# A change to a kernel

A Trainium2 kernel in raw Bass for eight cores. Each change is traced through the code before it is run; then its result is given, and at the end why.

## The inputs

From the reference program:

~~~python
kernel_name = 'mk_macaron_d2_jaxref_r8_9ea596'
~~~

The reference program's inputs, by name, type and shape, before any split over the cores:

~~~text
L0_attn_x: float32 [32, 256, 128]
L0_attn_w_qkv: float32 [384, 128]
L0_attn_w_proj: float32 [128, 128]
L0_attn_b_proj: float32 [128]
L0_ffn_W_r: float32 [128, 128]
L0_ffn_W_k: float32 [128, 128]
L0_ffn_W_v: float32 [128, 128]
L0_ffn_mu_r: float32 [128]
L0_ffn_mu_k: float32 [128]
L1_attn_W_qkv: float32 [128, 3072]
L1_attn_b_qkv: float32 [3072]
L1_attn_W_out: float32 [1024, 128]
L1_attn_b_out: float32 [128]
L1_ffn_weight: float32 [128, 128]
L1_ffn_alpha: float32 [1]
L1_ffn_bias: float32 [128]
~~~

## The kernel

This version passes the check below. Parts that the changes do not touch are left out, as marked.

~~~python
from contextlib import ExitStack
import numpy as np
import concourse.bass as bass
import concourse.mybir as mybir
from concourse.bass_utils import run_bass_kernel_spmd
F32 = mybir.dt.float32
F32R = mybir.dt.float32r
ALU = mybir.AluOpType
ACT = mybir.ActivationFunctionType
AX_X = mybir.AxisListType.X
CORES = 8
BATCH, S, C = 32, 256, 128
NB = BATCH // CORES
P = 128
J = S // P
H, D = 16, 64
HD = H * D
PAIRS = H // 2
# ... lines 19 to 21 left out
VW = 96
# ... lines 23 to 28 left out
HOP, CHAIN = 0.43, 0.36
AGAIN = 3.3
# ... lines 31 to 36 left out
def wait(eng, sem, value):
    if value > 0:
        eng.wait_ge(sem, value)
class Pair:
    def __init__(self, n):
        self.n = n
        self.b, self.pr = divmod(n, PAIRS)
        self.slot = n % 2
# ... lines 45 to 47 left out
    def exists(self):
        return 0 <= self.n < NB * PAIRS
def macaron_kernel(nc, x_in, w_qkv0, w_proj0, b_proj0, W_r, W_k, W_v, mu_r, mu_k,
                   W_qkv1, b_qkv1, W_out1, b_out1, w_tern, alpha, bias_tern, pos_t, x_out):
    ctx = ExitStack()
    with ctx:
        def sb(name, shape, dt=F32):
            return ctx.enter_context(nc.sbuf_tensor(name, shape, dt))
        def sem(name):
            return ctx.enter_context(nc.semaphore(name))
        def sems(prefix, names):
            return {n: sem(f"{prefix}_{n}") for n in names.split()}
        x = sb("x", [P, NB, J, C])
        ident, ones = sb("ident", [P, P]), sb("ones", [P, P])
# ... lines 62 to 66 left out
        FR, FK, FV, WQ, WK, WV, WP, TW = range(8)
# ... lines 68 to 79 left out
        WORK = 8 * S
        work = sb("work", [P, NB, WORK])
        def tile(at, count):
            return work[:, :, at * S:(at + count) * S]
# ... lines 84 to 89 left out
        wout = sb("wout", [P, PAIRS, C])
        bqkv = sb("bqkv", [P, 3, PAIRS])
        bqk = bqkv[:, 0:2]
        bv_row = sb("bv_row", [1, C])
        pos = sb("pos", [P, S])
        x_hi, x_lo = sb("x_hi", [P, NB, S], F32R), sb("x_lo", [P, NB, S], F32R)
        qk_parts = sb("qk_parts", [P, 2, 4, PAIRS, S], F32R)
        q_twice, k_ones = qk_parts[:, :, 0], qk_parts[:, :, 1]
        k_parts, q_rest = qk_parts[:, :, 2], qk_parts[:, :, 3]
        k_sum = sb("k_sum", [P, 2, S])
        v1 = sb("v1", [P, J, H, VW])
        nm1 = sb("nm1", [P, 2, 2 * J])
        m_rows = sb("m_rows", [2 * J, 2, P], F32R)
        p1 = sb("p1", [P, 2, 2, J, S])
        rden1 = sb("rden1", [P, 2, 2, J])
        outputs = sb("outputs", [P, 4 * HD])
        o1 = outputs[:, 0:J * HD].rearrange("p (j h d) -> p j h d", j=J, h=H)
        o1T = outputs[:, J * HD:J * HD + PAIRS * S].rearrange("p (i t) -> p i t", i=PAIRS)
        w1_raw = outputs[:, 0:3 * HD]
        banks = [ctx.enter_context(nc.psum_tensor(f"bank{i}", [P, 512], F32)) for i in range(8)]
        def halves(b, w=C):
            return banks[b][:, 0:J * w].rearrange("p (j c) -> p j c", j=J)
# ... lines 112 to 125 left out
        def setup_sync(sp):
# ... lines 127 to 140 left out
            for half in range(2):
                sp.dma_start(pos[half * D:(half + 1) * D, :], pos_t).then_inc(u["attn1_b_loaded"], 16)
# ... lines 143 to 146 left out
            for par, row in ((0, D), (1, 0)):
                sp.dma_start(k_ones[row:row + 1, par].bitcast(F32).rearrange("o i (h c) -> o (i h) c", c=P),
                             ones[0:PAIRS * J, :]).then_inc(u["ones_rows"], 16)
# ... lines 150 to 153 left out
        def setup_pool(pool):
            pool.memset(ident[:, :], 0.0).then_inc(u["ident_zeroed"], 1)
            pool.wait_ge(u["ident_zeroed"], 1)
            pool.affine_select(out=ident[:, :], in_=ident[:, :], compare_op=ALU.not_equal, fill=1.0, base=0,
# ... lines 158 to 162 left out
        def zeros_pool(par):
            def run(pool):
                pool.memset(k_ones[:, par].bitcast(F32), 0.0).then_inc(u["attn1_zeroed"], 1)
            return run
        def setup_pe(pe):
            for _ in range(WARM_UP):
                pe.transpose(banks[MU_BANK][:, 0:P], ident[:, :], ident[:, :])
            pe.wait_ge(u["ffn_w_loaded"], 16 * 5)
            pe.transpose(banks[MU_BANK][:, 0:2], mu_rows[:, :], ident[0:2, 0:2]).then_inc(u["mu_ready"], 1)
            pe.transpose(banks[FR_BANK][:, 0:P], w_raw[:, FR, :], ident[:, :]).then_inc(u["ffn_wT_ready"], 1)
            for i, k in enumerate((FK, FV)):
                mm = pe.transpose(banks[FKV_BANK][:, i * P:(i + 1) * P], w_raw[:, k, :], ident[:, :])
            mm.then_inc(u["ffn_wT_ready"], 1)
        def zeros_dve(dve):
            dve.memset(q_rest[:, 0].bitcast(F32), 0.0).then_inc(u["attn1_zeroed"], 1)
        def zeros_act(act):
            act.wait_ge(u["consts_ready"], N_CONSTS)
            act.activation(q_rest[:, 1].rearrange("p i (h c) -> p (i h) c", c=P),
                           ones[:, :].unsqueeze(1).to_broadcast([P, PAIRS * J, P]), ACT.Copy,
                           scale=0.0).then_inc(u["attn1_zeroed"], 1)
        def setup_dve(dve):
            dve.wait_ge(u["mu_ready"], 1)
            dve.tensor_copy(mu[:, 0:2], banks[MU_BANK][:, 0:2]).then_inc(u["mu_ready"], 1)
            dve.tensor_scalar(mu[:, 2:4], banks[MU_BANK][:, 0:2], -1.0, 1.0, ALU.mult, ALU.add).then_inc(u["mu_ready"], 1)
            dve.wait_ge(u["mu_ready"], 3)
            dve.wait_ge(u["ffn_wT_ready"], 1)
            for out, share in ((wT[:, FR, :], mu[:, 0:1]), (wr_prev[:, :], mu[:, 2:3])):
                dve.tensor_scalar(out, banks[FR_BANK][:, 0:P], share, None, ALU.mult).then_inc(u["ffn_w_ready"], 1)
        def setup_act(act):
            act.wait_ge(u["mu_ready"], 3)
            act.wait_ge(u["ffn_wT_ready"], 2)
            for out, share in ((wT[:, FK, :], mu[:, 1:2]), (wk_prev[:, :], mu[:, 3:4])):
                act.activation(out, banks[FKV_BANK][:, 0:P], ACT.Copy, scale=share).then_inc(u["ffn_w_ready"], 1)
            act.activation(wT[:, FV, :], banks[FKV_BANK][:, P:2 * P], ACT.Copy, scale=0.25).then_inc(u["ffn_w_ready"], 1)
        N_FFN_W = 5
        def late_setup_pe(pe):
            pe.wait_ge(u["attn0_w_loaded"], 16 * 2)
            pe.matmul(banks[ATTN0_BANK][:, 0:P], w_raw[:, WQ, :], w_raw[:, WK, :], start=True, stop=True)
            for i, k in enumerate((WV, WP)):
                mm = pe.transpose(banks[ATTN0_BANK][:, (i + 1) * P:(i + 2) * P], w_raw[:, k, :], ident[:, :])
            mm.then_inc(u["attn0_wT_ready"], 1)
            pe.wait_ge(u["mu_ready"], 3)
            pe.wait_ge(u["tern_w_loaded"], 16 * 2)
            pe.transpose(banks[TERN_BANK][:, 0:P], w_raw[:, TW, :], ident[:, :]).then_inc(u["tern_wT_ready"], 1)
            pe.wait_ge(u["tern_abs"], 1)
            pe.matmul(banks[TERN_BANK][:, P:P + 1], ones[:, :], tern[:, 0:1], start=True, stop=True
                      ).then_inc(u["tern_sum"], 1)
        def late_setup_act(act):
            at = banks[ATTN0_BANK]
            act.wait_ge(u["attn0_wT_ready"], 1)
            act.activation(w_A[:, :], at[:, 0:P], ACT.Copy, scale=ATTN0_SCALE).then_inc(u["attn0_w_ready"], 1)
            act.copy(wT[:, WV:WP + 1, :].rearrange("p k c -> p (k c)"), at[:, P:3 * P]).then_inc(u["attn0_w_ready"], 1)
        def tern_abs_dve(dve):
            dve.wait_ge(u["tern_w_loaded"], 16 * 2)
            dve.tensor_reduce(tern[:, 0:1], w_raw[:, TW, :], AX_X, ALU.add,
                              apply_absolute_value=True).then_inc(u["tern_abs"], 1)
        def late_setup_dve(dve):
            at = banks[TERN_BANK]
# ... lines 221 to 245 left out
        def w1_hi_act(i):
            def run(act):
                cols, (hi, _) = w1_piece(i)
                act.wait_ge(u["attn1_w_loaded"], 16)
                act.copy(hi, w1_raw[:, cols]).then_inc(u["w1_hi"], 1)
# ... lines 251 to 257 left out
        def v_ones_pool(pool):
            pool.memset(v1[:, :, :, D:VW], 1.0).then_inc(u["v_ones"], 1)
        def bqkv_pe(pe):
            pe.wait_ge(u["ffn_w_ready"], N_FFN_W)
            pe.wait_ge(u["attn1_b_loaded"], 16 * 4)
            pe.transpose(banks[BQKV_BANK][:, 0:3 * PAIRS], bqkv_rows[:, :],
                         ident[0:3 * PAIRS, 0:3 * PAIRS]).then_inc(u["bqkv_T_ready"], 1)
        def bqkv_act(act):
            act.wait_ge(u["bqkv_T_ready"], 1)
            act.copy(bqkv[:, :, :].rearrange("p z i -> p (z i)"),
                     banks[BQKV_BANK][:, 0:3 * PAIRS]).then_inc(u["bqk_ready"], 1)
        def bv_row_pe(pe):
            pe.wait_ge(u["bqk_ready"], 1)
            for i in range(PAIRS):
                mm = pe.matmul(banks[BQKV_BANK][0:1, P:2 * P], bqkv[:, 2, i:i + 1], wout[:, i, :],
                               start=(i == 0), stop=(i == PAIRS - 1))
            mm.then_inc(u["bv_row_ready"], 1)
        def bv_row_act(act):
            act.wait_ge(u["bv_row_ready"], 1)
            act.copy(bv_row[:, :], banks[BQKV_BANK][0:1, P:2 * P]).then_inc(u["bv_row_copied"], 1)
        def bout_pe(pe):
            pe.wait_ge(u["bv_row_copied"], 1)
            pe.matmul(banks[BQKV_BANK][:, P:2 * P], ones[0:1, :], bv_row[:, :], start=True, stop=True
                      ).then_inc(u["bv_rows_ready"], 1)
        def bout_dve(dve):
            dve.wait_ge(u["bias_loaded"], 16 * 3)
            dve.wait_ge(u["bv_rows_ready"], 1)
            dve.tensor_tensor(bout_b[:, :], bout_b[:, :], banks[BQKV_BANK][:, P:2 * P],
                              ALU.add).then_inc(u["bout_ready"], 1)
        LN = "stats moments var_ready rstd xn_ready t_ready"
        LN_PLAN = (("dve", "stats", 0.4), ("dve", "moments", 0.15), ("pool", "deviation", 0.96),
                   ("dve", "normalise", 0.51), ("pe", "turn", 0.22))
# ... lines 290 to 311 left out
        def turn_tokens(pe, q, s, out):
            for j in range(J):
                pe.wait_ge(q["xn_ready"], J * s + j + 1)
                mm = pe.transpose(out[:, j, :], xn[:, s, j, :], ident[:, :])
            mm.then_inc(q["t_ready"], 1)
        def bank_a(s):
            return banks[2 * s][:, 0:S]
        def bank_b(s):
            return banks[2 * s + 1][:, 0:S]
        def ffn_layer(q, before):
            first = before is None
            PLAN = LN_PLAN + (("act", "turned", 0.27), ("pe", "keys", 0.85), ("pe", "gates", 0.85, SIDE),
                              ("act", "relu", 0.27), ("act", "square", 0.31), ("act", "gate", 0.27, SIDE),
                              ("pe", "values", 0.43), ("dve", "branch", 0.34), ("dve", "update", 0.34))
            def pe(eng, step, s):
                if step == "turn":
# ... lines 328 to 330 left out
                elif step == "keys":
# ... lines 332 to 334 left out
                    eng.matmul(bank_a(s), wT[:, FK, :], xT[:, s, 1:1 + S], start=True, stop=False)
                    eng.matmul(bank_a(s), wk_prev[:, :], xT[:, s, 0:S], start=False, stop=True).then_inc(q["k_ready"], 1)
                elif step == "gates":
# ... lines 338 to 341 left out
                    for j in range(J):
                        eng.matmul(two(bank_b(s))[:, j, :], xT[:, s, 1 + j::J], wT[:, FR, :], start=True, stop=False)
                        mm = eng.matmul(two(bank_b(s))[:, j, :], xT[:, s, j:S:J], wr_prev[:, :], start=False, stop=True)
                    mm.then_inc(q["r_ready"], 1)
                elif step == "values":
                    eng.wait_ge(q["kact_ready"], s + 1)
                    for j in range(J):
                        mm = eng.matmul(two(bank_a(s))[:, j, :], kact[:, s, j::J], wT[:, FV, :], start=True, stop=True)
                    mm.then_inc(q["kv_ready"], 1)
            def act(eng, step, s):
                if step == "turned":
                    eng.wait_ge(q["t_ready"], s + 1)
                    eng.copy(in_order(xT[:, s, 1:1 + S]), two(bank_a(s))).then_inc(q["xT_ready"], 1)
# ... lines 355 to 363 left out
            def dve(eng, step, s):
                if step == "stats":
                    if not first:
                        eng.wait_ge(before["updated"], s + 1)
# ... lines 368 to 374 left out
                elif step == "normalise":
# ... lines 376 to 383 left out
                elif step == "update":
                    eng.wait_ge(q["branch_ready"], s + 1)
                    eng.tensor_tensor(x_flat[:, s, :], x_flat[:, s, :], branch[:, s, :],
                                      ALU.add).then_inc(q["updated"], 1)
# ... lines 388 to 390 left out
        def attn0_layer(q, before):
            PLAN = LN_PLAN + BIAS_PLAN + (
                ("act", "turned", 0.27), ("pe", "queries", 0.43), ("pe", "values", 0.43, SIDE), ("act", "queries", 0.27),
                ("act", "values", 0.27, SIDE), ("pe", "scores", 0.85), ("dve", "maxima", 0.6), ("act", "exp", 0.9),
                ("pe", "turn probs", 0.43), ("act", "turned probs", 0.48), ("dve", "denominators", 0.1, SIDE),
                ("pe", "weigh", 0.85), ("act", "divide", 0.32), ("pe", "project", 0.43), ("dve", "update", 0.34))
            def pe(eng, step, s):
                A, B = 2 * s, 2 * s + 1
                if step == "turn":
                    turn_tokens(eng, q, s, two(bank_a(s)))
                elif step == "queries":
# ... lines 402 to 404 left out
                    eng.matmul(bank_b(s), w_A[:, :], xT[:, s, 1:1 + S], start=True, stop=True).then_inc(q["xA_ready"], 1)
                elif step == "values":
                    for c in range(J):
                        mm = eng.matmul(two(bank_a(s))[:, c, :], xT[:, s, 1 + c * P:1 + (c + 1) * P], wT[:, WV, :],
                                        start=True, stop=True)
                    mm.then_inc(q["v_ready"], 1)
                elif step == "scores":
                    eng.wait_ge(q["xA_copied"], s + 1)
                    for j in range(J):
                        mm = eng.matmul(halves(B, S)[:, j, :], xA[:, s, j * P:(j + 1) * P], xT[:, s, 1:1 + S],
                                        start=True, stop=True)
                    mm.then_inc(q["s_ready"], 1)
                elif step == "turn probs":
                    eng.wait_ge(q["v_copied"], s + 1)
                    for j in range(J):
                        eng.wait_ge(q["exp_ready"], J * s + j + 1)
                        for c in range(J):
                            mm = eng.transpose(halves(A, S)[:, c, j * P:(j + 1) * P],
                                               prob[:, s, j * S + c * P:j * S + (c + 1) * P], ident[:, :])
                    mm.then_inc(q["pT_ready"], 1)
                elif step == "weigh":
                    eng.wait_ge(q["pT_copied"], s + 1)
                    for j in range(J):
                        for c in range(J):
                            mm = eng.matmul(two(bank_b(s))[:, j, :], probT[:, s, c * S + j * P:c * S + (j + 1) * P],
                                            v0[:, s, c * P:(c + 1) * P], start=(c == 0), stop=(c == J - 1))
                    mm.then_inc(q["o_ready"], 1)
                elif step == "project":
                    eng.wait_ge(q["o_copied"], J * (s + 1))
                    for j in range(J):
                        mm = eng.matmul(two(bank_b(s))[:, j, :], orow[:, s, j * C:(j + 1) * C], wT[:, WP, :],
                                        start=True, stop=True)
                    mm.then_inc(q["y_ready"], 1)
            def act(eng, step, s):
                A, B = 2 * s, 2 * s + 1
                if step == "turned":
                    eng.wait_ge(q["t_ready"], s + 1)
                    eng.copy(in_order(xT[:, s, 1:1 + S]), two(bank_a(s))).then_inc(q["xT_ready"], 1)
                elif step == "queries":
                    eng.wait_ge(q["xA_ready"], s + 1)
                    eng.copy(xA[:, s, :], bank_b(s)).then_inc(q["xA_copied"], 1)
                elif step == "values":
                    eng.wait_ge(q["v_ready"], s + 1)
                    eng.copy(v0[:, s, :], bank_a(s)).then_inc(q["v_copied"], 1)
                elif step == "exp":
                    eng.wait_ge(q["max_ready"], s + 1)
                    for j in range(J):
                        eng.activation(prob[:, s, j * S:(j + 1) * S], halves(B, S)[:, j, :], ACT.Exp,
                                       bias=nmax0[:, s, j:j + 1],
                                       accum_out=den0[:, s, j:j + 1]).then_inc(q["exp_ready"], 1)
                elif step == "turned probs":
                    eng.wait_ge(q["pT_ready"], s + 1)
                    eng.copy(probT[:, s, :], banks[A][:, :]).then_inc(q["pT_copied"], 1)
                elif step == "divide":
                    eng.wait_ge(q["den_ready"], s + 1)
                    eng.wait_ge(q["o_ready"], s + 1)
                    for j in range(J):
                        eng.activation(two(orow[:, s, :])[:, j], two(bank_b(s))[:, j], ACT.Copy,
                                       scale=rden0[:, s, j:j + 1]).then_inc(q["o_copied"], 1)
            def dve(eng, step, s):
                if step == "stats":
                    eng.wait_ge(before["updated"], s + 1)
# ... lines 467 to 469 left out
                elif step == "normalise":
                    ln_normalise(eng, q, s)
                elif step == "maxima":
                    eng.wait_ge(q["s_ready"], s + 1)
                    eng.tensor_reduce(nmax0[:, s, :], halves(2 * s + 1, S), AX_X, ALU.max,
                                      negate=True).then_inc(q["max_ready"], 1)
                elif step == "denominators":
                    eng.wait_ge(q["exp_ready"], J * (s + 1))
                    eng.reciprocal(rden0[:, s, :], den0[:, s, :]).then_inc(q["den_ready"], 1)
                elif step == "update":
                    eng.wait_ge(q["y_ready"], s + 1)
                    eng.wait_ge(q["bias_added"], s + 1)
                    eng.tensor_tensor(x_flat[:, s, :], x_flat[:, s, :], bank_b(s), ALU.add).then_inc(q["updated"], 1)
# ... lines 483 to 490 left out
        def tern_layer(q, before):
            PLAN = LN_PLAN + BIAS_PLAN + (("act", "turned", 0.27), ("pe", "project", 0.43), ("dve", "update", 0.34))
            def pe(eng, step, s):
                if step == "turn":
                    turn_tokens(eng, q, s, two(bank_a(s)))
                elif step == "project":
# ... lines 497 to 499 left out
                    for j in range(J):
                        mm = eng.matmul(two(bank_b(s))[:, j, :], xT[:, s, 1 + j * P:1 + (j + 1) * P], wT[:, TW, :],
                                        start=True, stop=True)
                    mm.then_inc(q["y_ready"], 1)
            def act(eng, step, s):
                eng.wait_ge(q["t_ready"], s + 1)
                eng.copy(xT[:, s, 1:1 + S], bank_a(s)).then_inc(q["xT_ready"], 1)
            def dve(eng, step, s):
                if step == "stats":
                    eng.wait_ge(before["updated"], s + 1)
# ... lines 510 to 512 left out
                elif step == "normalise":
                    ln_normalise(eng, q, s)
                elif step == "update":
                    eng.wait_ge(q["y_ready"], s + 1)
                    eng.wait_ge(q["bias_added"], s + 1)
                    eng.tensor_tensor(x_flat[:, s, :], x_flat[:, s, :], bank_b(s), ALU.add).then_inc(q["updated"], 1)
# ... lines 519 to 526 left out
        def split_layer(q, before):
# ... lines 528 to 530 left out
            def act(eng, step, s):
                eng.wait_ge(q["t_ready"], s + 1)
                eng.copy(x_hi[:, s, :], bank_a(s)).then_inc(q["x_hi_ready"], 1)
            def dve(eng, step, s):
                if step == "stats":
                    eng.wait_ge(before["updated"], s + 1)
# ... lines 537 to 539 left out
                elif step == "normalise":
                    ln_normalise(eng, q, s)
                elif step == "low":
                    eng.wait_ge(q["x_hi_ready"], s + 1)
                    eng.tensor_tensor(x_lo[:, s, :], bank_a(s), x_hi[:, s, :].bitcast(F32),
                                      ALU.subtract).then_inc(q["x_lo_ready"], 1)
# ... lines 546 to 553 left out
        FFN = LN + " xT_ready k_ready r_ready relu_ready gate_ready kact_ready kv_ready branch_ready updated"
        f_a, f_c = sems("fa", FFN), sems("fc", FFN)
        a_b = sems("ab", LN + " bias_added xT_ready xA_ready v_ready xA_copied v_copied s_ready "
                              "max_ready exp_ready pT_ready pT_copied den_ready o_ready o_copied y_ready updated")
        t_d = sems("td", LN + " bias_added xT_ready y_ready updated")
        s_e = sems("se", LN + " bias_added x_hi_ready x_lo_ready")
        t_f = sems("tf", LN + " bias_added xT_ready y_ready updated")
        layer_sems = (f_a, a_b, f_c, t_d, s_e)
        layers = (ffn_layer(f_a, None), attn0_layer(a_b, f_a), ffn_layer(f_c, a_b), tern_layer(t_d, f_c),
                  split_layer(s_e, t_d))
        q = sems("b", "k_ready q_ready q_hi_ready q_lo_ready k_sum_ready k_hi_ready k_lo_ready v_ready v_copied "
# ... lines 565 to 573 stand in the diff
        TG = PAIRS // 2
        SPLIT_Q, MAXIMA, SCORES, WEIGH_ODD = 1, 3, 5, 6
        MISC_USES = [(0, 0, "output", 2, 2), (0, 1, "turn", 0, 1), (1, 1, "values", 0, 0), (2, 0, "turn", 1, 1),
                     (2, 1, "tern turn", 0, 2), (3, 0, "values", 1, 0), (3, 1, "tern project", 0, 2),
                     (4, 0, "turn", 2, 1), (5, 0, "values", 2, 0), (6, 0, "turn", 3, 1), (6, 1, "values", 3, 0),
                     (7, 0, "output", 0, 1), (7, 1, "output", 1, 1)]
        OUT_LAST = 2
        LAST_OUTPUT = {(4, 1): (0, 1, 2), (5, 1): (3, 4, 5), (7, 0): (6, 7)}
        def last_output(t, place):
            return LAST_OUTPUT.get((t.pr, place)) if t.b == NB else None
# ... lines 584 to 586 left out
        LAST_STEP = (NB + 1) * PAIRS + 3
# ... lines 588 to 593 left out
        def misc_use(t, place):
            for pr, at, what, part, back in MISC_USES:
                if (pr, at) == (t.pr, place) and in_misc(what, t.b - back):
                    return what, part, t.b - back
            return None
        def misc_before(t, place):
            at = [use[:2] for use in MISC_USES].index((t.pr, place)) + len(MISC_USES) * t.b
# ... lines 601 to 604 left out
                    return what, part, b - back
            return None
        KEYS, KEY_PARTS, QUERIES, MAXIMA_OF, VALUES, WEIGHTS, SPLITS, BIASES = range(NB, NB + 8)
        CHAINS = NB + 8
        chain_plan = [[(at, *planned) for at, layer in enumerate(layers) for planned in layer["plan"]] for _ in range(NB)]
        chain_plan.append([(n, *planned) for n in range(EARLY_PAIRS) for planned in (
            ("pe", "keys", 0.33), ("dve", "sums", 0.4))])
        chain_plan.append([(n, *planned) for n in range(EARLY_PAIRS) for planned in (
            ("act", "split keys", 0.61), ("pool", "rest of keys", 1.6))])
# ... lines 614 to 620 stand in the diff
        chain_plan.append([(0, *planned) for planned in (
            ("dve", tern_abs_dve, 0.2), ("pe", late_setup_pe, 0.6), ("act", late_setup_act, 0.5),
            ("dve", late_setup_dve, 1.7), ("pool", late_setup_pool, 0.6), ("pool", zeros_pool(1), 1.75))])
        chain_plan.append([(i, *planned) for i in range(PIECES) for planned in (
            ("act", w1_hi_act(i), 0.52),
            ("dve", w1_lo(i), 0.6, SIDE) if i in DVE_PIECES else ("pool", w1_lo(i), 1.23, SIDE))])
        chain_plan.append([(0, *planned) for planned in (
            ("pe", bqkv_pe, 0.1), ("act", bqkv_act, 0.1), ("pe", bv_row_pe, 0.9), ("act", bv_row_act, 0.15),
            ("pe", bout_pe, 0.2), ("dve", bout_dve, 0.2), ("pool", v_ones_pool, 0.9))])
        END = len(layers) - 1
        made = [(SPLITS, PIECES - 1, HOP), (BIASES, 0, HOP)]
        after = {(KEYS, 0, "keys"): [(0, END, HOP)] + made, (QUERIES, 0, "queries"): [(0, END, HOP)] + made,
                 (VALUES, 1, "misc 1"): [(1, END, HOP)] + made, (2, 0, "turn"): [(WEIGHTS, 0, HOP)],
                 (0, 1, "queries"): [(WEIGHTS, 0, HOP)], (3, 0, "gates"): [(BIASES, 0, HOP)],
                 (0, END, "bias"): [(BIASES, 0, HOP)]}
        for n in range(EARLY_PAIRS):
# ... lines 637 to 643 stand in the diff
        ready = [*STARTS] + [0.0] * 5 + [*LOADED]
        ended = {}
        def could_begin(s):
            layer, engine, step = chain_plan[s][place[s]][:3]
            hop = 0.0 if last[s] is None else CHAIN if last[s] == engine else HOP
            begin = max(free[engine], ready[s] + hop)
            if (s, layer, step) == (0, 0, "keys"):
                begin = max(begin, FIRST_WEIGHTS)
            for chain, at, us in after.get((s, layer, step), ()):
# ... lines 653 to 664 left out
            place[s] += 1
            if place[s] == len(chain_plan[s]) or chain_plan[s][place[s]][0] != layer:
                ended[s, layer] = begin + us
        def run_chains(eng, name, pair_part=None):
            for _, s, at, step in chain_steps[name]:
                if s < NB:
                    layers[at][name](eng, step, s)
                elif s < WEIGHTS:
# ... lines 673 to 680 stand in the diff
                    eng.wait_ge(s_e["x_lo_ready"], t.b + 1)
                wait(eng, q["k_sum_ready"] if z else q["q_lo_ready"], t.n if z else 2 * t.n)
                cols = slice(t.pr * P, (t.pr + 1) * P)
                out = banks[K_BANK if z else Q_BANK][:, 0:S]
                eng.matmul(out, wqk_hi[:, z, cols], x_hi[:, t.b, :], start=True, stop=False)
# ... lines 686 to 713 stand in the diff
                for c in range(J):
                    keys = slice(c * P, (c + 1) * P)
                    out = halves(S_BANK[par], S)[:, c, :]
                    eng.matmul(out, k_parts[:, par, t.pr, keys], q_twice[:, par, t.pr, :], start=True, stop=False)
                    mm = eng.matmul(out, k_ones[:, par, t.pr, keys], q_rest[:, par, t.pr, :], start=False, stop=True)
                mm.then_inc(q["scores_ready"], 1)
            def weigh(t, par):
                if t.n == 0 and par == 0:
                    eng.wait_ge(s_e["x_lo_ready"], NB)
                    eng.wait_ge(u["v_ones"], 1)
                eng.wait_ge(q["exp_ready"], 2 * t.n + par + 1)
# ... lines 725 to 734 stand in the diff
                for i in pairs:
                    mm = eng.matmul(out, o1T[:, i, j * P:(j + 1) * P], wout[:, i, :],
                                    start=(i == 0), stop=(i == PAIRS - 1))
                return mm
            def misc(t, place):
                pairs = last_output(t, place)
                if pairs:
                    eng.wait_ge(q["oT_copied"], TG * (NB - 1) + pairs[-1] // 2 + 1)
                    eng.wait_ge(q["q_lo_ready"], 2 * NB * PAIRS)
                    eng.wait_ge(q["k_sum_ready"], NB * PAIRS)
                    for j in range(J):
                        mm = output(pairs, j, banks[LAST_BANK[j]][:, 0:C])
                        if pairs[-1] == PAIRS - 1:
                            mm.then_inc(q["y_ready"], 1)
# ... lines 749 to 753 left out
                if before is None:
                    eng.wait_ge(s_e["x_lo_ready"], MISC // 2 + 1)
                else:
# ... lines 757 to 759 left out
                    elif last == "turn":
                        eng.wait_ge(q["oT_copied"], last_b * TG + last_part + 1)
                    elif last == "tern turn":
                        eng.wait_ge(t_f["xT_ready"], last_b + 1)
                    elif last == "tern project":
                        eng.wait_ge(t_f["updated"], last_b + 1)
                    elif last_part == OUT_LAST:
                        eng.wait_ge(q["updated"], last_b + 1)
                if what == "values":
                    g, j = part // J, part % J
                    cols = slice(g * HG * D, (g + 1) * HG * D)
                    toks = slice(j * P, (j + 1) * P)
                    out = banks[MISC][:, :]
# ... lines 773 to 776 left out
                elif what == "turn":
                    eng.wait_ge(q["o_copied"], b * PAIRS + 2 * (part + 1))
                    for i in range(2):
                        for j in range(J):
                            at = 4 * part + 2 * i
                            mm = eng.transpose(banks[MISC][:, (i * J + j) * P:(i * J + j + 1) * P],
                                               o1[:, j, at:at + 2, :].rearrange("p h d -> p (h d)"), ident[:, :])
                    mm.then_inc(q["oT_ready"], 1)
                elif what == "output":
                    if part == 0:
                        eng.wait_ge(q["oT_copied"], TG * (b + 1))
                    j, pairs = ((0, (0, 1, 2, 3)), (0, (4, 5, 6, 7)), (1, range(PAIRS)))[part]
                    mm = output(pairs, j, halves(MISC)[:, j, :])
                    if part == OUT_LAST:
                        mm.then_inc(q["y_ready"], 1)
                elif what == "tern turn":
                    if b == NB - 1:
                        for _ in range(KEEP_WARM):
                            eng.transpose(banks[S_BANK[0]][:, 0:P], ident[:, :], ident[:, :])
                    turn_tokens(eng, t_f, b, halves(MISC))
                else:
                    eng.wait_ge(t_f["xT_ready"], b + 1)
                    for j in range(J):
                        mm = eng.matmul(halves(MISC)[:, j, :], xT[:, b, 1 + j * P:1 + (j + 1) * P], wT[:, TW, :],
                                        start=True, stop=True)
# ... lines 802 to 809 stand in the diff
                    if t.n == 0:
                        eng.wait_ge(u["w1_lo"], PIECES)
                    project(t, 1)
                elif name == "queries" and t.exists:
                    project(t, 0)
                elif name in ("misc 0", "misc 1"):
                    misc(t, int(name[-1]))
                elif name == "scores" and b.exists:
                    scores(b, 0)
                    scores(b, 1)
                elif name == "weigh even" and b.exists:
                    weigh(b, 0)
# ... lines 822 to 828 stand in the diff
                eng.wait_ge(q["scores_ready"], 2 * t.n + par + 1)
                wait(eng, q["pv_ready"], 2 * (t.n - 2) + par + 1)
                eng.activation(p1[:, t.slot, par, :, :], halves(S_BANK[par], S), ACT.Exp,
                               scale=ATTN1_SCALE).then_inc(q["exp_ready"], 1)
            def misc(t, place):
                use = misc_use(t, place)
                if use is None:
                    return
                what, part, b = use
                if what == "values":
                    g, j = part // J, part % J
                    eng.wait_ge(q["v_ready"], b * VG + part + 1)
                    wait(eng, q["pv_ready"], (b - 1) * H + (g + 1) * HG)
                    eng.copy(v1[:, j, g * HG:(g + 1) * HG, 0:D],
                             banks[MISC][:, :].rearrange("p (h d) -> p h d", d=D)).then_inc(q["v_copied"], 1)
                elif what == "turn":
                    eng.wait_ge(q["oT_ready"], b * TG + part + 1)
                    wait(eng, q["y_ready"], b)
                    eng.copy(o1T[:, 2 * part:2 * part + 2, :], halves(MISC, S)).then_inc(q["oT_copied"], 1)
                elif what == "tern turn":
                    eng.wait_ge(t_f["t_ready"], b + 1)
                    eng.copy(xT[:, b, 1:1 + S], banks[MISC][:, 0:S]).then_inc(t_f["xT_ready"], 1)
            def part(name, t):
                b, m = t.back(SCORES), t.back(MAXIMA)
# ... lines 853 to 859 stand in the diff
                    exp(b, 0)
                    exp(b, 1)
                elif name == "split keys" and t.exists:
                    if t.n == 0:
                        eng.wait_ge(u["attn1_zeroed"], 4)
                    eng.wait_ge(q["k_sum_ready"], t.n + 1)
                    for par in range(2):
                        r = HALF[par]
                        eng.copy(k_ones[r, par, t.pr, :], k_sum[r, t.slot, :]).then_inc(q["k_hi_ready"], 1)
                elif name == "queries" and t.exists:
                    if t.n == 0:
                        eng.wait_ge(u["bqk_ready"], 1)
                    eng.wait_ge(q["q_ready"], t.n + 1)
                    for par in range(2):
                        r = HALF[par]
                        eng.activation(q_twice[r, par, t.pr, :], banks[Q_BANK][r, 0:S], ACT.Identity,
                                       bias=bqk[r, 0, t.pr:t.pr + 1]).then_inc(q["q_hi_ready"], 1)
            return part
        ACT_PARTS = ("misc 0", "exp", "turned maxima", "queries", "misc 1", "split keys")
        def attn1_dve(eng):
# ... lines 880 to 896 stand in the diff
                    eng.wait_ge(s_e["bias_added"], NB)
                    for j in range(J):
                        eng.wait_ge(q["y_ready"], NB - 1 + j + 1)
                        eng.tensor_tensor(x[:, NB - 1, j], x[:, NB - 1, j], banks[LAST_BANK[j]][:, 0:C],
                                          ALU.add).then_inc(q["updated"], 1)
                    for j in range(J):
                        eng.wait_ge(q["updated"], NB - 1 + j + 1)
                        eng.bn_stats(stats[:, NB - 1, j, :], x[:, NB - 1, j, :]).then_inc(t_f["stats"], 1)
# ... lines 905 to 909 left out
                if what == "output" and part == OUT_LAST:
                    eng.wait_ge(q["y_ready"], b + 1)
                    eng.wait_ge(s_e["bias_added"], b + 1)
                    eng.tensor_tensor(x[:, b], x[:, b], halves(MISC), ALU.add).then_inc(q["updated"], 1)
                    eng.wait_ge(q["updated"], b + 1)
                    ln_stats(eng, t_f, b)
                    ln_moments(eng, t_f, b)
                elif what == "tern project":
                    eng.wait_ge(t_f["y_ready"], b + 1)
                    eng.wait_ge(t_f["bias_added"], b + 1)
                    eng.tensor_tensor(x[:, b], x[:, b], halves(MISC), ALU.add).then_inc(t_f["updated"], 1)
            def part(name, t):
                h, m, w = t.back(SPLIT_Q), t.back(MAXIMA), t.back(WEIGH_ODD)
                if name in ("maxima 0", "maxima 1") and m.exists:
                    reduce(m, int(name[-1]))
                elif name == "split queries" and h.exists:
                    if h.n == 0:
                        eng.wait_ge(u["attn1_zeroed"], 4)
                    for par in range(2):
                        r = HALF[par]
                        eng.wait_ge(q["q_hi_ready"], 2 * h.n + par + 1)
                        eng.scalar_tensor_tensor(out=q_rest[r, par, h.pr, :], in0=banks[Q_BANK][r, 0:S],
                                                 scalar=bqk[r, 0, h.pr:h.pr + 1],
                                                 in1=q_twice[r, par, h.pr, :].bitcast(F32),
                                                 op0=ALU.add, op1=ALU.subtract).then_inc(q["q_lo_ready"], 1)
                elif name in ("misc 0", "misc 1"):
                    misc(t, int(name[-1]))
                elif name == "sums" and t.exists:
# ... lines 938 to 940 left out
                    eng.wait_ge(q["k_ready"], t.n + 1)
                    wait(eng, q["k_lo_ready"], 2 * (t.n - 1))
                    wait(eng, q["k_hi_ready"], 2 * (t.n - 1))
                    eng.scalar_tensor_tensor(out=k_sum[:, t.slot, :], in0=banks[K_BANK][:, 0:S],
                                             scalar=bqk[:, 1, t.pr:t.pr + 1], in1=pos[:, :], op0=ALU.add,
                                             op1=ALU.add).then_inc(q["k_sum_ready"], 1)
                elif name == "norm" and w.exists:
                    norm(w)
# ... lines 949 to 955 stand in the diff
                eng.wait_ge(q["k_hi_ready"], 2 * t.n + par + 1)
                wait(eng, q["k_lo_ready"], 2 * t.n + par)
                eng.tensor_tensor(k_parts[r, par, t.pr, :], k_sum[r, t.slot, :],
                                  k_ones[r, par, t.pr, :].bitcast(F32), ALU.subtract).then_inc(q["k_lo_ready"], 1)
        def early_pool(eng):
            def part(name, t):
                before = chain_steps["pool"][:[what for _, *what in chain_steps["pool"]].index([KEY_PARTS, t.n, name])]
                _, s, at, step = before[-1]
# ... lines 964 to 971 left out
        def attn1_pool(eng):
            eng.wait_ge(s_e["bias_added"], NB)
            for n in range(LAST_STEP + 1):
                t = Pair(n)
                if t.exists and n >= EARLY_PAIRS:
                    rest_of_keys(eng, t)
                early, late = misc_use(t, 0), misc_use(t, 1)
                splits = 2 * min(t.n + 1, NB * PAIRS)
                normed = NB - 1 if PAIRS - 1 in (last_output(t, 0) or ()) else None
# ... lines 981 to 986 left out
                if late and late[0] == "tern turn":
# ... lines 988 to 990 left out
        def attn1_sync(eng):
            for n in range(LAST_STEP + 1):
                t = Pair(n)
                h, m = t.back(SPLIT_Q), t.back(MAXIMA)
                if h.exists:
                    for par in range(2):
                        r, o = HALF[par], HALF[1 - par]
                        eng.wait_ge(q["q_hi_ready"], 2 * h.n + par + 1)
# ... lines 999 to 1005 stand in the diff
                        eng.dma_start(q_rest[row:row + 1, par, m.pr, :].bitcast(F32)
                                      .rearrange("o (j p) -> o j p", j=J),
                                      m_rows[par * J:(par + 1) * J, m.slot, :].bitcast(F32)
                                      ).then_inc(m_placed[m.slot], 16)
                use = misc_use(t, 1)
                if use and use[0] == "tern project":
                    eng.wait_ge(t_f["updated"], use[2] + 1)
                    eng.dma_start(xout_v[:, use[2], :], x_flat[:, use[2], :]).then_inc(stored, 16)
# ... lines 1014 to 1025 left out
        def _(pe):
# ... lines 1027 to 1030 left out
            run_pairs("pe", PE_PARTS, pair_part)
# ... lines 1032 to 1040 left out
        def _(dve):
# ... lines 1042 to 1044 left out
            run_pairs("dve", DVE_PARTS, pair_part)
# ... lines 1046 to 1048 left out
def position_table():
    positions = np.arange(S, dtype=np.float32)[:, None]
    div = np.exp(np.arange(0, D, 2, dtype=np.float32) * np.float32(-(np.log(10000.0) / D)))
    table = np.zeros((S, D), np.float32)
    table[:, 0::2] = np.sin(positions * div)
    table[:, 1::2] = np.cos(positions * div)
    return np.ascontiguousarray(table.reshape(P, J, D).transpose(2, 1, 0).reshape(D, S))
def build_program(arrays):
    nc = bass.Bass("TRN2", target_bir_lowering=False)
    args = [nc.dram_tensor(name, shape, dt, kind="ExternalInput").ap() for name, shape, dt in arrays]
    args.append(nc.dram_tensor("out", (NB, S, C), F32, kind="ExternalOutput").ap())
# ... lines 1060 to 1069 left out
~~~

## The check

Each version is built for the chip and then run in the instruction-level simulator with its race detector on. The run must end, and the outputs must be finite and agree with the reference within bounds. A version can fail by a data race, a semaphore race, a deadlock, NaN or inf, wrong values, a read of memory that it has not written, or a refusal by the build. The simulator fills memory that was never written with NaN and refuses most reads of bytes that still belong to an earlier tile.

## Change 1, to the kernel above

~~~diff
--- before.py
+++ after.py
@@ -565,9 +565,9 @@
                       "max_scored max_ready mT_ready mT_copied scores_ready exp_ready pv_ready rden_ready o_copied "
                       "oT_ready oT_copied y_ready updated")
         m_placed = [sem(f"b_m_placed{i}") for i in range(2)]
-        again_placed = [sem(f"b_again_placed{i}") for i in range(4)]
+        again_placed = [sem(f"b_again_placed{i}") for i in range(PAIRS)]
         stored = sem("x_stored")
-        Q_BANK, K_BANK, MAX_BANK, MISC, S_BANK, O_BANK = 0, 1, 2, 3, (4, 5), (6, 7)
+        Q_BANK, K_BANK, MAX_BANK, MISC, S_BANK, O_BANK = 0, 1, (2, 7), 3, (4, 5), 6
         LAST_BANK = (Q_BANK, K_BANK)
         HALF = (slice(0, D), slice(D, P))
         VG = J * G
@@ -614,7 +614,7 @@
         chain_plan.append([(n, *planned) for n in range(EARLY_PAIRS) for planned in (
             ("dve", "split queries", 0.79), ("pe", "queries", 0.33), ("act", "queries", 0.72)) if n or planned[0] != "dve"])
         chain_plan.append([(n, *planned) for n in range(MAXIMA, MAXIMA + EARLY_MAXIMA) for planned in (
-            ("pe", "maxima 0", 0.43), ("dve", "maxima 0", 0.6), ("pe", "maxima 1", 0.43), ("dve", "maxima 1", 0.6),
+            ("pe", "maxima", 0.5), ("dve", "maxima 0", 0.65), ("dve", "maxima 1", 0.65),
             ("pe", "turn maxima", 0.11), ("act", "turned maxima", 0.2))])
         chain_plan.append([(n, engine, f"misc {at}", 0.65) for n in range(EARLY_VALUES) for at in range(2)
                            if misc_use(Pair(n), at) for engine in ("pe", "act")])
@@ -637,7 +637,8 @@
             after[KEY_PARTS, n, "split keys"] = [(KEYS, n, HOP)]
             if n >= 2:
                 after[KEYS, n, "sums"] = [(KEY_PARTS, n - 2, HOP)]
-            after[MAXIMA_OF, n + MAXIMA, "maxima 0"] = [(1, END, HOP), (KEY_PARTS, n, HOP), (QUERIES, n, AGAIN)]
+            after[MAXIMA_OF, n + MAXIMA, "maxima"] = [(1, END, HOP), (3, END - 1, HOP), (KEY_PARTS, n, HOP),
+                                                      (QUERIES, n, HOP)]
         chain_steps = {name: [] for name in ("pe", "act", "dve", "pool")}
         free = dict.fromkeys(chain_steps, 0.0)
         place, last = [0] * CHAINS, [None] * CHAINS
@@ -673,8 +674,8 @@
                     pair_part(step, Pair(at))
                 else:
                     step(eng)
-        def o_pair(slot):
-            return banks[O_BANK[slot]][:, 0:2 * J * VW].rearrange("p (h j w) -> p h j w", h=2, j=J)
+        def o_pair():
+            return banks[O_BANK][:, 0:2 * J * VW].rearrange("p (h j w) -> p h j w", h=2, j=J)
         def attn1_pe(eng):
             def project(t, z):
                 if z == 1 and t.pr == 0:
@@ -686,28 +687,33 @@
                 eng.matmul(out, wqk_hi[:, z, cols], x_lo[:, t.b, :], start=False, stop=False)
                 eng.matmul(out, wqk_lo[:, z, cols], x_hi[:, t.b, :], start=False,
                            stop=True).then_inc(q["k_ready"] if z else q["q_ready"], 1)
-            def row_max(t, par):
+            def row_max(t):
+                if t.n == 0:
+                    eng.wait_ge(s_e["x_lo_ready"], MAX_BANK[0] // 2 + 1)
+                    eng.wait_ge(t_d["updated"], MAX_BANK[1] // 2 + 1)
+                eng.wait_ge(q["q_hi_ready"], 2 * (t.n + 1))
+                eng.wait_ge(q["k_hi_ready"], 2 * (t.n + 1))
+                wait(eng, q["max_ready"], 2 * t.n)
+                wait(eng, q["mT_copied"], t.n)
+                for j in range(J):
+                    for par in range(2):
+                        r = HALF[par]
+                        mm = eng.matmul(halves(MAX_BANK[par], S)[:, j, :], q_twice[r, par, t.pr, j * P:(j + 1) * P],
+                                        k_ones[r, par, t.pr, :], start=True, stop=True)
+                        if j == J - 1:
+                            mm.then_inc(q["max_scored"], 1)
+            def turn_maxima(t):
+                eng.wait_ge(q["max_ready"], 2 * (t.n + 1))
+                eng.transpose(banks[MAX_BANK[0]][0:2 * J, 0:P], nm1[:, t.slot, :], ident[:, :]).then_inc(q["mT_ready"], 1)
+            def scores(t, par):
+                if t.n == 0:
+                    eng.wait_ge(s_e["x_lo_ready"], S_BANK[par] // 2 + 1)
                 if t.n == 0 and par == 0:
-                    eng.wait_ge(s_e["x_lo_ready"], MAX_BANK // 2 + 1)
                     eng.wait_ge(u["attn1_zeroed"], 4)
                     eng.wait_ge(u["ones_rows"], 16 * 2)
                 if par == 0:
-                    eng.wait_ge(again_placed[t.pr % 4], 32 * (2 * t.b + t.pr // 4 + 1))
+                    eng.wait_ge(again_placed[t.pr], 32 * (t.b + 1))
                     eng.wait_ge(q["k_lo_ready"], 2 * (t.n + 1))
-                    wait(eng, q["mT_copied"], t.n)
-                else:
-                    eng.wait_ge(q["max_ready"], 2 * t.n + 1)
-                for j in range(J):
-                    mm = eng.matmul(halves(MAX_BANK, S)[:, j, :], q_twice[:, par, t.pr, j * P:(j + 1) * P],
-                                    k_parts[:, par, t.pr, :], start=True, stop=True)
-                mm.then_inc(q["max_scored"], 1)
-            def turn_maxima(t):
-                eng.wait_ge(q["max_ready"], 2 * (t.n + 1))
-                eng.transpose(banks[MAX_BANK][0:2 * J, 0:P], nm1[:, t.slot, :], ident[:, :]).then_inc(q["mT_ready"], 1)
-            def scores(t, par):
-                if t.n == 0:
-                    eng.wait_ge(s_e["x_lo_ready"], S_BANK[par] // 2 + 1)
-                if par == 0:
                     eng.wait_ge(m_placed[t.slot], 32 * (t.n // 2 + 1))
                     eng.wait_ge(q["q_lo_ready"], 2 * (t.n + 1))
                 wait(eng, q["exp_ready"], 2 * t.n + par - 1)
@@ -725,10 +731,10 @@
                 if par == 0:
                     if t.pr % PG == 0:
                         eng.wait_ge(q["v_copied"], t.b * VG + J * (t.pr // PG + 1))
-                    wait(eng, q["o_copied"], t.n - 1)
+                    wait(eng, q["o_copied"], t.n)
                 for j in range(J):
                     for c in range(J):
-                        mm = eng.matmul(o_pair(t.slot)[:, par, j, :], p1[:, t.slot, par, c, j * P:(j + 1) * P],
+                        mm = eng.matmul(o_pair()[:, par, j, :], p1[:, t.slot, par, c, j * P:(j + 1) * P],
                                         v1[:, c, 2 * t.pr + par, :], start=(c == 0), stop=(c == J - 1))
                 mm.then_inc(q["pv_ready"], 1)
             def output(pairs, j, out):
@@ -802,8 +808,8 @@
                     mm.then_inc(t_f["y_ready"], 1)
             def part(name, t):
                 m, b, w = t.back(MAXIMA), t.back(SCORES), t.back(WEIGH_ODD)
-                if name in ("maxima 0", "maxima 1") and m.exists:
-                    row_max(m, int(name[-1]))
+                if name == "maxima" and m.exists:
+                    row_max(m)
                 elif name == "turn maxima" and m.exists:
                     turn_maxima(m)
                 elif name == "keys" and t.exists:
@@ -822,7 +828,7 @@
                 elif name == "weigh odd" and w.exists:
                     weigh(w, 1)
             return part
-        PE_PARTS = ("maxima 0", "weigh odd", "misc 0", "maxima 1", "scores", "keys", "queries", "turn maxima",
+        PE_PARTS = ("maxima", "weigh odd", "misc 0", "scores", "keys", "queries", "turn maxima",
                     "misc 1", "weigh even")
         def attn1_act(eng):
             def exp(t, par):
@@ -853,7 +859,7 @@
                 if name == "turned maxima" and m.exists:
                     eng.wait_ge(q["mT_ready"], m.n + 1)
                     wait(eng, m_placed[m.slot], 32 * (m.n // 2))
-                    eng.copy(m_rows[:, m.slot, :], banks[MAX_BANK][0:2 * J, 0:P]).then_inc(q["mT_copied"], 1)
+                    eng.copy(m_rows[:, m.slot, :], banks[MAX_BANK[0]][0:2 * J, 0:P]).then_inc(q["mT_copied"], 1)
                 elif name in ("misc 0", "misc 1"):
                     misc(t, int(name[-1]))
                 elif name == "exp" and b.exists:
@@ -880,17 +886,17 @@
             def norm(t):
                 eng.wait_ge(q["pv_ready"], 2 * (t.n + 1))
                 wait(eng, q["o_copied"], t.n - 1)
-                eng.reciprocal(rden1[:, t.slot, :, :], o_pair(t.slot)[:, :, :, D]).then_inc(q["rden_ready"], 1)
+                eng.reciprocal(rden1[:, t.slot, :, :], o_pair()[:, :, :, D]).then_inc(q["rden_ready"], 1)
                 eng.wait_ge(q["rden_ready"], t.n + 1)
                 wait(eng, q["oT_ready"], (t.b - 1) * TG + t.pr // 2 + 1)
                 eng.tensor_tensor(o1[:, :, 2 * t.pr:2 * t.pr + 2, :].rearrange("p j h d -> p h j d"),
-                                  o_pair(t.slot)[:, :, :, 0:D],
+                                  o_pair()[:, :, :, 0:D],
                                   rden1[:, t.slot, :, :].unsqueeze(3).to_broadcast([P, 2, J, D]),
                                   ALU.mult).then_inc(q["o_copied"], 1)
             def reduce(t, par):
                 eng.wait_ge(q["max_scored"], 2 * t.n + par + 1)
                 wait(eng, q["mT_ready"], t.n - 1)
-                eng.tensor_reduce(nm1[:, t.slot, par * J:(par + 1) * J], halves(MAX_BANK, S), AX_X, ALU.max,
+                eng.tensor_reduce(nm1[:, t.slot, par * J:(par + 1) * J], halves(MAX_BANK[par], S), AX_X, ALU.max,
                                   negate=True).then_inc(q["max_ready"], 1)
             def misc(t, place):
                 if PAIRS - 1 in (last_output(t, place) or ()):
@@ -949,7 +955,7 @@
                 elif name == "normalise" and t.pr == NORMALISE_AT and 0 <= t.b - 2 < NB:
                     ln_normalise(eng, t_f, t.b - 2)
             return part
-        DVE_PARTS = ("maxima 0", "split queries", "maxima 1", "misc 0", "normalise", "sums", "norm", "misc 1")
+        DVE_PARTS = ("split queries", "maxima 0", "maxima 1", "norm", "misc 0", "normalise", "sums", "misc 1")
         def rest_of_keys(eng, t):
             for par in range(2):
                 r = HALF[par]
@@ -999,7 +1005,7 @@
                         eng.wait_ge(q["k_hi_ready"], 2 * h.n + par + 1)
                         eng.dma_start(qk_parts[o, par, 0:3:2, h.pr, :].bitcast(F32),
                                       qk_parts[r, par, 0:2, h.pr, :].bitcast(F32)
-                                      ).then_inc(again_placed[h.pr % 4], 16)
+                                      ).then_inc(again_placed[h.pr], 16)
                 if m.exists:
                     eng.wait_ge(q["mT_copied"], m.n + 1)
                     for par, row in ((0, D), (1, 0)):
~~~

### Trace

1. The hunks, in order.
   - `again_placed` grows from 4 to `PAIRS` = 8 semaphores. `MAX_BANK` becomes banks (2, 7) and `O_BANK` the single bank 6.
   - The early chain plan has one PE step "maxima" in place of two. Its `after` entry gains `(3, END - 1, HOP)`, and `AGAIN` becomes `HOP`.
   - `o_pair()` loses its slot.
   - `row_max` does both heads on 64 partitions each, from `q_twice[r]` and `k_ones[r]`, into banks 2 and 7. The zeroed, ones, again and k_lo waits move to `scores`.
   - `weigh` waits `o_copied` at `t.n`.
   - `part` and `PE_PARTS` are renamed. ACT reads `MAX_BANK[0]`; `norm` and `reduce` take the new banks.
   - `DVE_PARTS` is reordered. The sync DMA increments `again_placed[h.pr]`.

2. `again_placed` counts. Pair n = 8b + pr puts two DMAs of 16 on semaphore pr. After batch b the total is 32(b+1), and `scores` waits for exactly that: pair 0 waits 32, pair 13 (b=1, pr=5) waits 64, pair 31 waits 128. Can pair n+8 add to it before the wait? Its DMA needs `q_hi_ready` for n+8, hence `q_ready` from `project(n+8, 0)`, issued on PE at step n+8 after `scores(n)` at step n+5. No mixing. With four semaphores, pair n+4's DMA (step n+5) would meet this later wait; eight avoid that.

3. First use of the banks. Bank 2 is `bank_a(1)`, last read by the split layer's `low` step; `x_lo_ready >= 2//2+1 = 2` covers it. Bank 7 is `bank_b(3)`, last read by the tern update of s=3; the split layer's printed accesses use only `bank_a`. The wait `t_d["updated"] >= 7//2+1 = 4` covers it. Bank 6 is `bank_a(3)`, and `weigh` keeps `x_lo_ready >= NB`. The setup banks' numbers are left out, but the setup work precedes these layers.

4. Reuse of banks 2 and 7. `row_max(t)` waits `max_ready >= 2t.n` and `mT_copied >= t.n`. For t=1 both reduces of pair 0 and the ACT copy from bank 2 are over; for t=31 the values are 62 and 31. `turn_maxima(t)` writes bank 2 only after `max_ready >= 2(t.n+1)`, so no reduce is reading. While DVE reduces bank 2 after `max_scored >= 2n+1`, PE may be writing bank 7. That increment sits on the (j=1, par=0) matmul, the last one into bank 2, and only bank 7's (j=1, par=1) remains. The Trainium skill (TensorE) states that matmuls complete in program order, so the count is sound.

5. Two row tiles now alternate: partitions 0–63 for par 0, 64–127 for par 1. The PSUM page of the Trainium skill warns that different row tiles must not write one bank at once. Here par 0 always goes to bank 2 and par 1 to bank 7, so the hazard is avoided. Each matmul is a complete `start=True, stop=True` group; a later start in the same bank clears bits and not the j=0 data. The operands are [64,128] and [64,256] with equal start partitions 0 or 64, and the output is [128,256] fp32 inside one bank.

6. Do the half rows hold the right data? ACT writes `q_twice[r, par, pr]` (query plus bias) and `k_ones[r, par, pr]` (rounded key). PE waits `q_hi_ready` and `k_hi_ready` at 2(t.n+1). The result is the product of rounded parts, slightly unlike the former maximum, which added the key's remainder. The same -m row is added to every key's score of a query, and the denominator comes from the ones column of `v1`, so m cancels. A small error in m gives no overflow.

7. The `attn1_zeroed` wait left `row_max`. Can the m DMA now write a row of `q_rest` before that tensor is zeroed? The DMA waits `mT_copied`, that follows `mT_ready`, and PE reached it after `k_hi_ready`. ACT's first "split keys" waits `attn1_zeroed >= 4` before incrementing `k_hi_ready`. The four zeroings are thus ordered before the DMA. `ones_rows` concerns only the other half of `k_ones`, which `row_max` does not read; `scores` waits 32 for it.

8. `scores(t, 0)` reads the other halves of `q_twice` and `k_parts` (again DMA), `k_parts[r]` (`k_lo_ready`), `q_rest` (`q_lo_ready`, `m_placed`). All waits precede par 0, and par 1 follows on the same queue. Overwriting eight pairs later starts from `project(n+8)`, behind both `row_max(n)` and `scores(n)` on PE. Nothing is uncovered.

9. Single O bank. `weigh(t, 0)` waits `o_copied >= t.n`: 0 for the first pair, 1 for pair 1, 31 for the last. `o_copied` is incremented by the divide after `rden_ready`, so both DVE reads of bank 6 are over. `weigh(t, 1)` writes the same bank with no DVE reader, since `norm(t)` needs `pv_ready >= 2(t.n+1)`. The (par, j) groups each finish over c before the next start.

10. Does that wait close a cycle? At step T, PE runs maxima(T-3), weigh odd(T-6), misc 0, scores(T-5), keys(T), queries(T), turn maxima(T-3), misc 1, weigh even(T-5). The last needs norm(T-6). DVE at step T first runs split queries(T-1), fed by ACT at T-1, then maxima 0 and 1, fed by PE's first part, then norm(T-6), fed by PE's second. DVE reaches norm without anything PE issues later. At T=20, weigh even(15) needs `o_copied` 15, given by norm(14), which needs weigh odd(14) earlier in that step. PE queries(T) needs split queries(T-1), DVE's first part. Turn maxima needs only the two reduces. The opposite direction is clear too.

11. Other waits on `norm`. Its `oT_ready` wait for batch b part pr//2 is on the preceding batch's turns, at steps 8b, 8b+2, 8b+4 and 8b+6, while the norms needing them run at 8b+6 onward; pr 6 runs at 8b+12. The PE turn at step 8b+6 needs `o_copied` 8b for batch b-1, and norm(8b-1) ran at step 8b+5. DVE's output part 2 in misc 0 needs PE misc 0, behind weigh odd alone of the changed parts. No loop appears.

12. Early chains. `Pair(n+MAXIMA).back(MAXIMA)` is pair n, and the `after` key uses the new name "maxima". Its entries cover x_lo of s=1, the tern update of s=3, the keys' parts and the ACT queries, matching the printed waits. The AGAIN delay is gone with the DMA wait. How `run_pairs` skips early parts is left out, so the renamed part's handling there is not visible.

13. Weighing. The riskiest new accesses are the two-tile matmuls into banks 2 and 7 and the single bank 6. The first is closed by separate banks plus `t_d["updated"] >= 4`, the second by `wait(eng, q["o_copied"], t.n)`. No fault was found on the printed lines, and the forecast is a pass, with residual doubt in the left-out scheduling lines.

Verdict before the run: it passes the check (chance of passing: 87 in 100).

### Result

The version passed the check. It also gave the right result on a Trainium2 chip.

## Why change 1 passed

A near version failed with a semaphore race:

~~~text
SemaphoreRace: SP (I-98) increments semaphore 237:b_again_placed0 from 32 to 48 and is not ordered after PE (I-1133)'s wait for it >= 32, which can be met by SP (I-68) (incremented it to 16), SP (I-71) (incremented it to 32) and also by SP (I-71) (incremented it to 32) and this update: on hardware the wait may pass after either.
~~~

From that version to this one:

~~~diff
--- before.py
+++ after.py
@@ -566,5 +566,5 @@
                       "oT_ready oT_copied y_ready updated")
         m_placed = [sem(f"b_m_placed{i}") for i in range(2)]
-        again_placed = [sem(f"b_again_placed{i}") for i in range(4)]
+        again_placed = [sem(f"b_again_placed{i}") for i in range(PAIRS)]
         stored = sem("x_stored")
         Q_BANK, K_BANK, MAX_BANK, MISC, S_BANK, O_BANK = 0, 1, (2, 7), 3, (4, 5), 6
@@ -713,5 +713,5 @@
                     eng.wait_ge(u["ones_rows"], 16 * 2)
                 if par == 0:
-                    eng.wait_ge(again_placed[t.pr % 4], 32 * (2 * t.b + t.pr // 4 + 1))
+                    eng.wait_ge(again_placed[t.pr], 32 * (t.b + 1))
                     eng.wait_ge(q["k_lo_ready"], 2 * (t.n + 1))
                     eng.wait_ge(m_placed[t.slot], 32 * (t.n // 2 + 1))
@@ -956,5 +956,5 @@
                     ln_normalise(eng, t_f, t.b - 2)
             return part
-        DVE_PARTS = ("maxima 0", "split queries", "maxima 1", "misc 0", "normalise", "sums", "norm", "misc 1")
+        DVE_PARTS = ("split queries", "maxima 0", "maxima 1", "norm", "misc 0", "normalise", "sums", "misc 1")
         def rest_of_keys(eng, t):
             for par in range(2):
@@ -1006,5 +1006,5 @@
                         eng.dma_start(qk_parts[o, par, 0:3:2, h.pr, :].bitcast(F32),
                                       qk_parts[r, par, 0:2, h.pr, :].bitcast(F32)
-                                      ).then_inc(again_placed[h.pr % 4], 16)
+                                      ).then_inc(again_placed[h.pr], 16)
                 if m.exists:
                     eng.wait_ge(q["mT_copied"], m.n + 1)
~~~

The risky place is `again_placed`. The again-DMA wait has moved from `row_max` to `scores`, two steps later on PE. SP issues pair n's two DMAs at step n+1, while `scores` of pair n runs at step n+5. With four semaphores, pair 4's DMAs add to `b_again_placed0` too, and they need only `q_hi_ready` and `k_hi_ready` of pair 4, which do not depend on `scores` of pair 0 or on the end of pair 0's DMAs. The near version's message shows this: SP (I-98) raises the count from 32 to 48, and PE (I-1133)'s wait for 32 may be met by I-68 and I-71, or by I-71 and I-98. That wait is pair 0's in `scores`, since on this semaphore only pair 0 waits for 32.

The rule for a `wait_ge` on a semaphore that only DMAs raise is that an increment which the wait did not count must be ordered after that wait or after the increments that the wait counted; it races only when it is ordered after neither. The Trainium skill's DMA page gives the chip's reason: a DMA's 16 counts arrive one engine at a time, so two in flight on one semaphore can fill each other's count.

With `sem(f"b_again_placed{i}") for i in range(PAIRS)`, the next increment on a pair's semaphore comes from pair n+8. It needs `q_hi_ready` of n+8, hence `project` of n+8, which PE issues after `scores` of n. The wait `32 * (t.b + 1)` equals everything incremented by then.

The trace in hindsight. The forecast was right. Step 2 decided it: the total 32(b+1) and the order through `project(n+8, 0)` both hold, and it named the overlap that four semaphores would give. Recounted: pair 0 waits 32, pair 13 waits 64, pair 31 waits 128.

Step 11's step numbers hold, but its words "behind weigh odd alone of the changed parts" are false: `PE_PARTS` puts "maxima" ahead of "misc 0" as well. No loop follows, since at step T that part is `row_max` of pair T-3, and its `max_ready` and `mT_copied` waits are for pairs up to T-4, which DVE and ACT serve at step T-1.

Step 12 left `run_pairs`' skipping open and step 3 the setup bank numbers; the pass shows no fault from either.

To carry over. When a wait on a DMA semaphore shared in rotation moves later in the consumer's stream, recount whether the next user's increments are still ordered after that wait, or else after the increments that it counts.
